# A change to a kernel

A Trainium2 kernel in raw Bass for eight cores. Each change is traced through the code before it is run; then its result is given, and at the end why.

## The inputs

From the reference program:

~~~python
kernel_name = 'mk_sandwich_d1_jaxref_1024_971cbe'
def setup_inputs(seed: int = 0):
    np.random.seed(seed)
    _w = jnp.asarray
    def _L0_attn_setup():
        import jax, jax.numpy as jnp
        import numpy as np
        B, N, D_IN, D_OUT = (4, 2048, 1024, 1024)
        key = jax.random.key(seed)
        k = jax.random.split(key, 6)
        x = jax.random.normal(k[0], (B, N, D_IN), dtype=jnp.float32)
        sc_in = 1.0 / np.sqrt(D_IN)
        sc_out = 1.0 / np.sqrt(D_OUT)
        W_spin = jax.random.uniform(k[1], (D_OUT, D_IN), jnp.float32, -sc_in, sc_in)
        b_spin = jax.random.uniform(k[2], (D_OUT,), jnp.float32, -sc_in, sc_in)
        W_global = jax.random.uniform(k[3], (D_OUT, D_OUT), jnp.float32, -sc_out, sc_out)
        W_J = jax.random.uniform(k[4], (D_OUT, D_OUT), jnp.float32, -sc_out, sc_out)
        beta = jnp.ones((1,), dtype=jnp.float32)
        return {'x': x, 'W_spin': W_spin, 'b_spin': b_spin, 'W_global': W_global, 'W_J': W_J, 'beta': beta}
    _L0_attn_in = _L0_attn_setup()
    def _L0_ffn_setup():
        import jax, jax.numpy as jnp
        import numpy as np
        DIM = 1024
        HIDDEN = 3072
        SCALE = 1.0 / 127.0
        def _dequant(w_int, dtype):
            return w_int.astype(dtype) * jnp.asarray(SCALE, dtype)
        key = jax.random.key(seed)
        k_x, k_g, k_u, k_d = jax.random.split(key, 4)
        x = jax.random.normal(k_x, (4, 2048, DIM), dtype=jnp.float32)
        w_gate = jax.random.randint(k_g, (HIDDEN, DIM), -127, 128, dtype=jnp.int32)
        w_up = jax.random.randint(k_u, (HIDDEN, DIM), -127, 128, dtype=jnp.int32)
        w_down = jax.random.randint(k_d, (DIM, HIDDEN), -127, 128, dtype=jnp.int32)
        return {'x': x, 'w_gate': w_gate, 'w_up': w_up, 'w_down': w_down}
    _L0_ffn_in = _L0_ffn_setup()
    _d = {
        "L0_attn_x": _L0_attn_in["x"],
        "L0_attn_W_spin": _L0_attn_in["W_spin"],
        "L0_attn_b_spin": _L0_attn_in["b_spin"],
        "L0_attn_W_global": _L0_attn_in["W_global"],
        "L0_attn_W_J": _L0_attn_in["W_J"],
        "L0_attn_beta": _L0_attn_in["beta"],
        "L0_ffn_w_gate": _L0_ffn_in["w_gate"],
        "L0_ffn_w_up": _L0_ffn_in["w_up"],
        "L0_ffn_w_down": _L0_ffn_in["w_down"],
    }
    _x0 = _d["L0_attn_x"]
    _d["L0_attn_x"] = jax.random.normal(jax.random.fold_in(jax.random.key(seed), 1), (4, 4096, 1024), dtype=_x0.dtype)
    del _x0
    return _d
~~~

## The kernel

This version passes the check below. Parts that the changes do not touch are left out, as marked.

~~~python
import numpy as np
from contextlib import ExitStack
import concourse.bass as bass
import concourse.mybir as mybir
from concourse.bass_utils import run_bass_kernel_spmd
F32 = mybir.dt.float32
BF16 = mybir.dt.bfloat16
I32 = mybir.dt.int32
AF = mybir.ActivationFunctionType
ALU = mybir.AluOpType
AX = mybir.AxisListType
P = 128
N = 4096
T = 2048
D = 1024
H = 3072
KC = D // P
HC = H // P
NT = N // P
NQ = T // P
NBLK = N // 512
EPS = 1e-5
INV32 = 1.0 / 32.0
INV127 = 1.0 / 127.0
RSQRT_MAGIC = float(0x5F3759DF)
KB = 1024
XSLOTS = 8
XAHEAD = 6
PHASE_A = ([("s", 0, 0), ("s", 1, 0), ("s", 0, 1), ("s", 1, 1)]
# ... lines 30 to 32 left out
DONE = {(kind, b): 4 * pos + 4 for pos, (kind, b, h) in enumerate(PHASE_A)
        if h == 1}
N_GRP = 4 * len(PHASE_A)
NPT = 8
SCALED_BY = "dadaadad"
UNITS = ([(0, 0), (0, 1), (0, 2), (1, 0), (1, 1), (1, 2), (0, 3), (1, 3)]
         + [(hb, tb) for hb in range(2, HC) for tb in range(4)])
N_UNIT = len(UNITS)
LAST_UNIT = {hb: max(n for n, u in enumerate(UNITS) if u[0] == hb)
             for hb in range(HC)}
def build_program():
    nc = bass.Bass("TRN2", target_bir_lowering=False)
    x_d = nc.dram_tensor("x", [N, D], F32, kind="ExternalInput").ap()
    wspT_d = nc.dram_tensor("wspT", [D, D], F32, kind="ExternalInput").ap()
    wjT_d = nc.dram_tensor("wjT", [D, D], F32, kind="ExternalInput").ap()
    wglT_d = nc.dram_tensor("wglT", [D, D], F32, kind="ExternalInput").ap()
    bcol_d = nc.dram_tensor("b_col", [P, KC], F32, kind="ExternalInput").ap()
    beta_d = nc.dram_tensor("beta_col", [P, 1], F32, kind="ExternalInput").ap()
    wg_d = nc.dram_tensor("wg", [HC, P, KC, P], I32, kind="ExternalInput").ap()
    wu_d = nc.dram_tensor("wu", [HC, P, KC, P], I32, kind="ExternalInput").ap()
    wdT_d = nc.dram_tensor("wdT", [H, D], I32, kind="ExternalInput").ap()
    out_d = nc.dram_tensor("out", [T, D], F32, kind="ExternalOutput").ap()
    x1_d = nc.dram_tensor("x1_sc", [T, D], F32, kind="ExternalOutput").ap()
    x_t = x_d.rearrange("(k p) d -> k p d", p=P)
    x1_t = x1_d.rearrange("(k p) d -> k p d", p=P)
    out_t = out_d.rearrange("(k p) d -> k p d", p=P)
# ... lines 59 to 61 left out
    wd_r = wdT_d.rearrange("(c p) d -> p c d", p=P)
    ctx = ExitStack()
    with ctx:
        def sem(name):
            return ctx.enter_context(nc.semaphore(name))
        def sems(name, n):
            return [sem(f"{name}{i}") for i in range(n)]
# ... lines 69 to 77 left out
        d_xn2T = sem("d_xn2T")
        d_xr = sems("d_xr", 2)
        d_x1st = sems("d_x1st", 2)
        d_gu = sems("d_gu", 3)
        d_wd = sem("d_wd")
        d_x1ld = sems("d_x1ld", 4)
        d_out = sems("d_out", 4)
        v_seq = sem("v_seq")
# ... lines 86 to 94 left out
        v_x1 = sem("v_x1")
        v_xn2 = sem("v_xn2")
        v_h = sem("v_h")
        v_var4 = sem("v_var4")
        v_c4 = sem("v_c4")
        v_o = sem("v_o")
        a_h2 = sem("a_h2")
# ... lines 102 to 106 left out
        a_exp = sem("a_exp")
        a_tanh = sem("a_tanh")
        a_silu = sem("a_silu")
        a_sd4 = sem("a_sd4")
        a_out = sem("a_out")
        p_tr = sem("p_tr")
        p_grp = sem("p_grp")
        p_g = sem("p_g")
        p_qk = sem("p_qk")
        p_pv = sem("p_pv")
        p_gate = sem("p_gate")
        p_up = sem("p_up")
        p_dn = sem("p_dn")
        l_sg = sem("l_sg")
        base = (nc.sbuf_base + 31) // 32 * 32
        def at(name, shape, dt, off):
            return nc.alloc_sbuf_tensor_at(name, shape, dt, offset=base + off)
        eT = at("eT", [P, KC, T], BF16, 0)
        xn2T = at("xn2T", [P, KC, T], BF16, 0)
        s_FM = at("s_FM", [P, KC, N], BF16, 32 * KB)
        s_tok = at("s_tok", [P, NT, D], BF16, 96 * KB)
        xs = at("xs", [P, XSLOTS, D], F32, 96 * KB)
# ... lines 129 to 141 left out
        mf_bc = at("mf_bc", [P, KC, P], BF16, 200 * KB)
        xn2 = at("xn2", [P, D], BF16, 202 * KB)
        ident = at("ident", [P, P], BF16, 202 * KB)
        wgu = at("wgu", [P, 3, 2, KC, P], BF16, 32 * KB)
        silu_b = at("silu_b", [P, 2, 512], F32, 44 * KB)
        h_act = at("h_act", [P, HC, T], BF16, 48 * KB)
        wdT = at("wdT_sb", [P, HC, D], BF16, 144 * KB)
        x1b = at("x1b", [P, 4, D], F32, 0)
        ob = at("ob", [P, 4, D], F32, 16 * KB)
        so = [204 * KB]
        def small(name, n):
            t = at(name, [P, n], F32, so[0])
            so[0] += (4 * n + 31) // 32 * 32
            return t
# ... lines 156 to 179 left out
        ps = ctx.enter_context(nc.psum_tensor("ps", [P, 8, 512], F32))
        def bank(i):
            return ps[:, i, :]
        def bank2(i):
            return ps[:, i:i + 2, :].rearrange("p a f -> p (a f)")
        def tbank(i):
            return ps[:, i, :].bitcast(BF16)
        def p_view(q):
            return S_sb[:, q, :].bitcast(BF16)[:, 0:1024]
        def scaled(k):
            e = SCALED_BY[k]
            return ({"d": v_xn, "a": a_xn}[e], SCALED_BY[:k + 1].count(e))
        ND0 = SCALED_BY.count("d")
        def pv_bank(t):
            return 6 if t < NQ - 1 else 2
        block = ctx.enter_context(nc.Block())
        def sync_prog(sp):
            def xn_transpose(k):
                b = k // 4
                sp.wait_ge(v_xn, ND0 + k - NPT + 1)
                if b >= 3:
                    sp.wait_ge(p_grp, DONE[("s", b - 3)])
                sp.dma_start_transpose(
                    out=xnT[b % 3][:, :, (k % 4) * P:(k % 4 + 1) * P],
                    in_=xn[:, k % XSLOTS, :]).then_inc(d_xnT[k % XSLOTS], 16)
# ... lines 205 to 235 left out
            for t in range(NQ + 2):
                u = t - 2
                for q in range(4):
# ... lines 239 to 247 left out
                    if q == 1 and u >= 0:
                        sp.wait_ge(v_xn2, u + 1)
                        sp.wait_ge(p_qk, 4 * (u + 1))
                        sp.dma_start_transpose(
                            out=xn2T[:, :, u * P:(u + 1) * P], in_=xn2[:]
                            ).then_inc(d_xn2T, 16)
            def x1_load(t):
                if t < 4:
                    sp.wait_ge(p_up, N_UNIT)
                    sp.wait_ge(d_x1st[t % 2], 16 * (NQ // 2))
                else:
                    sp.wait_ge(v_o, t - 3)
                sp.dma_start(out=x1b[:, t % 4, :], in_=x1_t[t]
                             ).then_inc(d_x1ld[t % 4], 16)
            for t in range(4):
                x1_load(t)
            for t in range(NQ):
                if t + 4 < NQ:
                    x1_load(t + 4)
                if t < NQ - 1:
                    sp.wait_ge(a_out, t + 1)
                    sp.dma_start(out=out_t[t], in_=ob[:, t % 4, :]
                                 ).then_inc(d_out[t % 4], 16)
            sp.wait_ge(v_o, NQ + 1)
            sp.dma_start(out=out_t[NQ - 1][:, 512:D], in_=ob[:, 3, 512:D]
                         ).then_inc(d_out[3], 16)
            for i in range(4):
                sp.wait_ge(d_out[i], 16 * (NQ // 4) + (16 if i == 3 else 0))
            for i in range(2):
                sp.wait_ge(d_x1st[i], 16 * (NQ // 2))
        def pool_prog(gp):
            gp.dma_start(out=b_col[:], in_=bcol_d).then_inc(d_small, 16)
# ... lines 280 to 301 left out
                             ).then_inc(d_wgl, 16)
            for t in range(2):
                gp.dma_start(out=xr[:, t, :], in_=x_t[t]).then_inc(d_xr[t], 16)
            gp.wait_ge(v_g, 1)
            for t in range(1, NQ + 2):
                if t - 1 < NQ:
                    gp.wait_ge(d_stok[(t - 1) // 8], 128)
                    if t >= 2:
                        gp.wait_ge(a_tanh, t - 1)
                    gp.tensor_tensor(out=sg[:], in0=s_tok[:, t - 1, :],
                                     in1=g_bc[:], op=ALU.add
                                     ).then_inc(l_sg, 1)
                if t == NQ:
                    gp.wait_ge(p_qk, 4 * NQ)
                    gp.wait_ge(d_pT[3], 16 * NQ)
                    for hb in range(3):
                        gp.dma_start(out=wgu[:, hb, 0], in_=wg_d[hb]
                                     ).then_inc(d_gu[hb], 16)
                        gp.dma_start(out=wgu[:, hb, 1], in_=wu_d[hb]
                                     ).then_inc(d_gu[hb], 16)
                u = t - 2
                if u >= 0:
                    gp.wait_ge(v_x1, u + 1)
                    gp.dma_start(out=x1_t[u], in_=xr[:, u % 2, :]
                                 ).then_inc(d_x1st[u % 2], 16)
                    if t < NQ:
                        gp.wait_ge(d_x1st[t % 2], 16 * (t // 2))
                        gp.wait_ge(v_xn2, u + 1)
                        gp.dma_start(out=xr[:, t % 2, :], in_=x_t[t]
                                     ).then_inc(d_xr[t % 2], 16)
            gp.wait_ge(a_tanh, NQ)
            for hb in range(3, HC):
                gp.wait_ge(p_up, LAST_UNIT[hb - 3] + 1)
                gp.dma_start(out=wgu[:, hb % 3, 0], in_=wg_d[hb]
                             ).then_inc(d_gu[hb % 3], 16)
                gp.dma_start(out=wgu[:, hb % 3, 1], in_=wu_d[hb]
                             ).then_inc(d_gu[hb % 3], 16)
                if 6 <= hb < 18 and hb % 2 == 0:
                    i = (hb - 6) // 2
                    gp.dma_start(out=wdT[:, 4 * i:4 * i + 4, :],
                                 in_=wd_r[:, 4 * i:4 * i + 4, :]
                                 ).then_inc(d_wd, 16)
        def pe_prog(pe):
            def tile_transposes(k):
                pe.wait_ge(*scaled(k))
                for j in range(KC):
                    tr = pe.transpose(tbank(k)[:, j * P:(j + 1) * P],
                                      xn[:, k, j * P:(j + 1) * P], ident[:])
                tr.then_inc(p_tr, 1)
# ... lines 351 to 353 left out
            for pos, (kind, b, h) in enumerate(PHASE_A):
                w = wspT if kind == "s" else wjT
                b0 = 4 * (pos % 2)
                def moving(i):
                    if kind == "s":
                        return xnT[b % 3][:, i, :]
                    return s_FM[:, i, b * 512:(b + 1) * 512]
# ... lines 361 to 387 left out
                for c in range(4):
# ... lines 389 to 391 left out
                    for i in range(KC):
                        mm = pe.matmul(bank(b0 + c), w[:, i, o:o + P],
                                       moving(i), start=(i == 0),
                                       stop=(i == KC - 1))
                    mm.then_inc(p_grp, 1)
            def scores(t):
                for q in range(4):
                    n = 4 * t + q
                    slot = n % 3
                    if n < 3:
                        pe.wait_ge(a_ev, N_GRP - 8 + 2 * slot + 2)
                    else:
                        pe.wait_ge(v_sev, n - 2)
                    for half in range(2):
                        m0 = q * 1024 + half * 512
                        for j in range(KC):
                            mm = pe.matmul(bank(2 * slot + half),
                                           eT[:, j, t * P:(t + 1) * P],
                                           s_FM[:, j, m0:m0 + 512],
                                           start=(j == 0), stop=(j == KC - 1))
                    mm.then_inc(p_qk, 1)
            def values(t):
                for q in range(4):
                    if t == 0:
                        pe.wait_ge(d_stok[q], 128)
                        if q == 0:
                            pe.wait_ge(v_g, 1)
                    elif q == 0 and t < NQ - 1:
                        pe.wait_ge(v_z, t)
                    elif q == 0:
                        pe.wait_ge(v_sev, 4 * NQ)
                    pe.wait_ge(d_pT[q], 16 * (t + 1))
                    for nb in range(2):
                        for m in range(8 * q, 8 * q + 8):
                            mm = pe.matmul(bank(pv_bank(t) + nb), pT[:, m, :],
                                           s_tok[:, m, nb * 512:(nb + 1) * 512],
                                           start=(m == 0), stop=(m == NT - 1))
                    mm.then_inc(p_pv, 1)
# ... lines 430 to 433 left out
            for nb in range(2):
                for j in range(KC):
                    mm = pe.matmul(bank(6 + nb), mf_bc[:, j, :],
                                   wglT[:, j, nb * 512:(nb + 1) * 512],
                                   start=(j == 0), stop=(j == KC - 1))
            mm.then_inc(p_g, 1)
            for t in range(1, NQ):
                scores(t)
                values(t - 1)
            values(NQ - 1)
            for n, (hb, tb) in enumerate(UNITS):
                pe.wait_ge(d_gu[hb % 3], 32 * (hb // 3 + 1))
                pe.wait_ge(d_xn2T, 16 * (4 * tb + 4))
                if n < 2:
                    pe.wait_ge(v_sev, 4 * NQ)
                elif n < 4:
                    pe.wait_ge(v_z, NQ)
                else:
                    pe.wait_ge(a_silu, n - 3)
                for j in range(KC):
                    mm = pe.matmul(bank(n % 4), wgu[:, hb % 3, 0, j, :],
                                   xn2T[:, j, tb * 512:(tb + 1) * 512],
                                   start=(j == 0), stop=(j == KC - 1))
                mm.then_inc(p_gate, 1)
                if n >= 4:
                    pe.wait_ge(v_h, n - 3)
                for j in range(KC):
                    mm = pe.matmul(bank(4 + n % 4), wgu[:, hb % 3, 1, j, :],
                                   xn2T[:, j, tb * 512:(tb + 1) * 512],
                                   start=(j == 0), stop=(j == KC - 1))
                mm.then_inc(p_up, 1)
            pe.wait_ge(d_wd, 16 * 6)
            for t in range(NQ):
                slot = t % 4
                if t % 4 == 0:
                    pe.wait_ge(v_h, N_UNIT - 4 + t // 4 + 1)
                if t == 0:
                    pe.wait_ge(a_silu, N_UNIT - 2)
                elif t == 1:
                    pe.wait_ge(a_silu, N_UNIT)
                elif t == 2:
                    pe.wait_ge(v_h, N_UNIT - 2)
                elif t == 3:
                    pe.wait_ge(v_h, N_UNIT)
                else:
                    pe.wait_ge(v_o, t - 3)
                for nb in range(2):
                    for c in range(HC):
                        mm = pe.matmul(bank(2 * slot + nb),
                                       h_act[:, c, t * P:(t + 1) * P],
                                       wdT[:, c, nb * 512:(nb + 1) * 512],
                                       start=(c == 0), stop=(c == HC - 1))
                    mm.then_inc(p_dn, 1)
        def act_prog(s):
            for k in range(XSLOTS):
# ... lines 489 to 493 left out
            def xnT_copy(k):
                s.wait_ge(p_tr, k + 1)
                s.copy(out=xnT[k // 4][:, :, (k % 4) * P:(k % 4 + 1) * P],
                       in_=tbank(k).rearrange("p (j f) -> p j f", f=P)
                       ).then_inc(a_xnT, 1)
            def sqrt0(k):
                s.wait_ge(v_var0, k + 1)
                s.activation(out=sd0[:, k:k + 1],
                             in_=mv0[:, 2 * k + 1:2 * k + 2],
                             func=AF.Sqrt, bias=eps_col[:]).then_inc(a_sd0, 1)
# ... lines 504 to 516 left out
            for pos, (kind, b, h) in enumerate(PHASE_A):
                for c4_ in range(4):
# ... lines 519 to 526 left out
                                                    c * NBLK + b + 1]
                                     ).then_inc(a_ev, 1)
                    else:
                        s.copy(out=eT[:, c, b * 512:(b + 1) * 512],
                               in_=src).then_inc(a_ev, 1)
            for t in range(NQ + 2):
                u = t - 2
# ... lines 534 to 548 left out
            for n in range(N_UNIT):
                s.wait_ge(p_gate, n + 1)
                if n == 0:
                    s.wait_ge(p_qk, 4 * NQ)
                if n >= 2:
                    s.wait_ge(v_h, n - 1)
                s.activation(out=silu_b[:, n % 2, :], in_=bank(n % 4),
                             func=AF.Silu).then_inc(a_silu, 1)
            for t in range(NQ):
                par = t % 2
                s.wait_ge(v_var4, t + 1)
                if t >= 2:
                    s.wait_ge(v_o, t - 1)
                s.activation(out=sd4[:, par:par + 1],
                             in_=mv4[:, 2 * par + 1:2 * par + 2],
                             func=AF.Sqrt, bias=eps_col[:]).then_inc(a_sd4, 1)
                f1 = D if t < NQ - 1 else 512
                s.wait_ge(v_c4, t + 1)
                if t == NQ - 1:
                    s.wait_ge(d_out[3], 16 * (NQ // 4 - 1))
                    s.activation(out=ob[:, 3, 512:D], in_=bank(7),
                                 func=AF.Identity, bias=c4[:, par:par + 1],
                                 scale=r4[:, par:par + 1]).then_inc(a_h2, 1)
                s.wait_ge(v_o, t + 1)
                s.activation(out=ob[:, t % 4, 0:f1], in_=ob[:, t % 4, 0:f1],
                             func=AF.Identity, bias=c4[:, par:par + 1],
                             scale=1.0).then_inc(a_out, 1)
            s.wait_ge(a_out, NQ)
            s.dma_start(out=out_t[NQ - 1][:, 0:512], in_=ob[:, 3, 0:512]
                        ).then_inc(d_out[3], 16)
        def vec_prog(v):
            seq = [0]
            def mark(i):
                i.then_inc(v_seq, 1)
                seq[0] += 1
            def settle():
                v.wait_ge(v_seq, seq[0])
# ... lines 586 to 689 left out
            def row_max(t):
                v.wait_ge(v_sev, 4 * t + 4)
                v.tensor_reduce(out=nmx[:, t % 2:t % 2 + 1],
                                in_=mx[:, 4 * (t % 2):4 * (t % 2) + 4],
                                op=ALU.max, axis=AX.X, negate=True
                                ).then_inc(v_nmax, 1)
# ... lines 696 to 719 left out
            def ln1_stats(u):
                v.wait_ge(a_tanh, u + 1)
                stats(a_bf, 0)
# ... lines 723 to 734 left out
            def ln2_stats(u):
                v.wait_ge(v_x1, u + 1)
                stats(xr[:, u % 2, :], 12)
            def ln2_apply(u):
                rsqrt(nw[:, 9:10], mv[:, 3:4], 127.0 * 127.0, 1)
                if u >= 1:
                    v.wait_ge(d_xn2T, 16 * u)
                v.tensor_scalar(out=xn2[:], in0=xr[:, u % 2, :],
                                scalar1=mv[:, 2:3], scalar2=nw[:, 9:10],
                                op0=ALU.subtract, op1=ALU.mult
                                ).then_inc(v_xn2, 1)
            def h_mul(n):
                hb, tb = UNITS[n]
                v.wait_ge(a_silu, n + 1)
                v.wait_ge(p_up, n + 1)
                v.scalar_tensor_tensor(
                    out=h_act[:, hb, tb * 512:(tb + 1) * 512],
                    in0=silu_b[:, n % 2, :], scalar=INV127,
                    in1=bank(4 + n % 4), op0=ALU.mult, op1=ALU.mult
                    ).then_inc(v_h, 1)
            for t in range(NQ + 1):
                u = t - 2
# ... lines 757 to 785 left out
            ln2_stats(u)
            h_mul(1)
            ln2_apply(u)
            for n in range(2, N_UNIT):
                h_mul(n)
            for t in range(NQ):
                par = t % 2
                slot = t % 4
                o = 24 * par
                v.wait_ge(p_dn, 2 * t + 1)
                v.bn_stats(out=st6[:, o:o + 6], in_=bank(2 * slot))
                v.wait_ge(p_dn, 2 * t + 2)
                mark(v.bn_stats(out=st6[:, o + 6:o + 12],
                                in_=bank(2 * slot + 1)))
                settle()
# ... lines 801 to 813 left out
                v.scalar_tensor_tensor(out=c4[:, par:par + 1],
                                       in0=r4[:, par:par + 1],
                                       scalar=nm4[:, par:par + 1],
                                       in1=c1[:, t:t + 1], op0=ALU.mult,
                                       op1=ALU.add).then_inc(v_c4, 1)
                v.wait_ge(d_x1ld[slot], 16 * (t // 4 + 1))
                if t >= 4:
                    v.wait_ge(d_out[slot], 16 * (t // 4))
                f1 = D if t < NQ - 1 else 512
                v.scalar_tensor_tensor(out=ob[:, slot, 0:f1],
                                       in0=bank2(2 * slot)[:, 0:f1],
                                       scalar=r4[:, par:par + 1],
                                       in1=x1b[:, slot, 0:f1],
                                       op0=ALU.mult, op1=ALU.add
                                       ).then_inc(v_o, 1)
            v.wait_ge(a_h2, 1)
            v.tensor_tensor(out=ob[:, 3, 512:D], in0=ob[:, 3, 512:D],
                            in1=x1b[:, 3, 512:D], op=ALU.add
                            ).then_inc(v_o, 1)
        block.sync(sync_prog)
# ... lines 834 to 838 left out
_NC_CACHE = None
def _get_nc():
    global _NC_CACHE
    if _NC_CACHE is None:
        _NC_CACHE = build_program()
    return _NC_CACHE
# ... lines 845 to 863 left out
    wdT = np.ascontiguousarray(wd.T)
# ... lines 865 to 885 left out
~~~

## The check

Each version is built for the chip and then run in the instruction-level simulator with its race detector on. The run must end, and the outputs must be finite and agree with the reference within bounds. A version can fail by a data race, a semaphore race, a deadlock, NaN or inf, wrong values, a read of memory that it has not written, or a refusal by the build. The simulator fills memory that was never written with NaN and refuses most reads of bytes that still belong to an earlier tile.

## Change 1, to the kernel above

~~~diff
--- before.py
+++ after.py
@@ -35,11 +35,16 @@
 N_GRP = 4 * len(PHASE_A)
 NPT = 8
 SCALED_BY = "dadaadad"
-UNITS = ([(0, 0), (0, 1), (0, 2), (1, 0), (1, 1), (1, 2), (0, 3), (1, 3)]
-         + [(hb, tb) for hb in range(2, HC) for tb in range(4)])
+UNITS = [(0, 0), (1, 0), (0, 1), (1, 1), (0, 2), (1, 2), (0, 3), (1, 3)]
 N_UNIT = len(UNITS)
-LAST_UNIT = {hb: max(n for n, u in enumerate(UNITS) if u[0] == hb)
-             for hb in range(HC)}
+NPAIR = HC // 2
+STEPS = [(p_, q_) for p_ in range(1, NPAIR) for q_ in range(2)]
+N_STEP = len(STEPS)
+PRODUCTS = [(1, 0), (1, 1), (4, 0), (3, 0), (4, 1), (3, 1), (5, 0), (2, 0),
+            (5, 1), (2, 1), (7, 0), (6, 0), (7, 1), (6, 1)]
+NP = len(PRODUCTS)
+def product_done(it, m, gu):
+    return NP * it + PRODUCTS.index((m, gu)) + 1
 def build_program():
     nc = bass.Bass("TRN2", target_bir_lowering=False)
     x_d = nc.dram_tensor("x", [N, D], F32, kind="ExternalInput").ap()
@@ -78,8 +83,8 @@
         d_xn2T = sem("d_xn2T")
         d_xr = sems("d_xr", 2)
         d_x1st = sems("d_x1st", 2)
-        d_gu = sems("d_gu", 3)
-        d_wd = sem("d_wd")
+        d_gu = [sems("d_gu0_", 2), sems("d_gu1_", 2)]
+        d_wd = sems("d_wd", HC)
         d_x1ld = sems("d_x1ld", 4)
         d_out = sems("d_out", 4)
         v_seq = sem("v_seq")
@@ -95,6 +100,10 @@
         v_x1 = sem("v_x1")
         v_xn2 = sem("v_xn2")
         v_h = sem("v_h")
+        v_u = sem("v_u")
+        v_ws = sem("v_ws")
+        v_c = sem("v_c")
+        v_hs = sem("v_hs")
         v_var4 = sem("v_var4")
         v_c4 = sem("v_c4")
         v_o = sem("v_o")
@@ -107,6 +116,8 @@
         a_exp = sem("a_exp")
         a_tanh = sem("a_tanh")
         a_silu = sem("a_silu")
+        a_cp = sem("a_cp")
+        a_sl = sem("a_sl")
         a_sd4 = sem("a_sd4")
         a_out = sem("a_out")
         p_tr = sem("p_tr")
@@ -116,13 +127,18 @@
         p_pv = sem("p_pv")
         p_gate = sem("p_gate")
         p_up = sem("p_up")
+        p_m = sem("p_m")
         p_dn = sem("p_dn")
         l_sg = sem("l_sg")
+        l_ws = sem("l_ws")
+        l_e = sem("l_e")
         base = (nc.sbuf_base + 31) // 32 * 32
         def at(name, shape, dt, off):
             return nc.alloc_sbuf_tensor_at(name, shape, dt, offset=base + off)
-        eT = at("eT", [P, KC, T], BF16, 0)
-        xn2T = at("xn2T", [P, KC, T], BF16, 0)
+        eT = [at("eT_0", [P, KC, 1024], BF16, 0),
+              at("eT_1", [P, KC, 1024], BF16, 16 * KB)]
+        xn2T = [at("xn2T_0", [P, KC, 1024], BF16, 0),
+                at("xn2T_1", [P, KC, 1024], BF16, 16 * KB)]
         s_FM = at("s_FM", [P, KC, N], BF16, 32 * KB)
         s_tok = at("s_tok", [P, NT, D], BF16, 96 * KB)
         xs = at("xs", [P, XSLOTS, D], F32, 96 * KB)
@@ -142,12 +158,27 @@
         mf_bc = at("mf_bc", [P, KC, P], BF16, 200 * KB)
         xn2 = at("xn2", [P, D], BF16, 202 * KB)
         ident = at("ident", [P, P], BF16, 202 * KB)
-        wgu = at("wgu", [P, 3, 2, KC, P], BF16, 32 * KB)
-        silu_b = at("silu_b", [P, 2, 512], F32, 44 * KB)
-        h_act = at("h_act", [P, HC, T], BF16, 48 * KB)
-        wdT = at("wdT_sb", [P, HC, D], BF16, 144 * KB)
-        x1b = at("x1b", [P, 4, D], F32, 0)
-        ob = at("ob", [P, 4, D], F32, 16 * KB)
+        u_x = [at("u_x0", [P, 3, 4, 512], BF16, 32 * KB),
+               at("u_x1", [P, 3, 4, 512], BF16, 44 * KB)]
+        wraw = [at("wraw0", [P, 2, 2, 1024], BF16, 56 * KB),
+                at("wraw1", [P, 2, 2, 1024], BF16, 70 * KB)]
+        wsum = [at("wsum0", [P, 2, 3, 512], BF16, 64 * KB),
+                at("wsum1", [P, 2, 3, 512], BF16, 78 * KB)]
+        tmp = [at(f"tmp{i}", [P, 512], F32, (84 + 2 * i) * KB)
+               for i in range(6)]
+        t_m1, t_14, t_13 = tmp[0:2], tmp[2:4], tmp[4:6]
+        silu_b = tmp[0:2]
+        h_act = at("h_act", [P, HC, T], BF16, 96 * KB)
+        x1b = at("x1b", [P, 4, D], F32, 16 * KB)
+        ob = [at(f"ob{i}", [P, D], F32, o * KB)
+              for i, o in enumerate((47, 51, 70, 74))]
+        wd_home = ([192 + 2 * i for i in range(6)]
+                   + [56 + 2 * i for i in range(7)]
+                   + [2 * i for i in range(8)]
+                   + [32 + 2 * i for i in range(3)])
+        wdT = [at(f"wdT{c}", [P, D], BF16, wd_home[c] * KB)
+               for c in range(HC)]
+        WD_EARLY, WD_MID = 6, 13
         so = [204 * KB]
         def small(name, n):
             t = at(name, [P, n], F32, so[0])
@@ -184,6 +215,21 @@
             return ps[:, i:i + 2, :].rearrange("p a f -> p (a f)")
         def tbank(i):
             return ps[:, i, :].bitcast(BF16)
+        def tokens(tiles, t):
+            return tiles[t // 8], slice((t % 8) * P, (t % 8 + 1) * P)
+        def w_operand(s_, gu, m):
+            raw, ext = wraw[s_], wsum[s_]
+            return {1: ext[:, gu, 0, :], 2: ext[:, gu, 1, :],
+                    3: raw[:, gu, 0, 0:512], 4: raw[:, gu, 1, 512:1024],
+                    5: ext[:, gu, 2, :], 6: raw[:, gu, 1, 0:512],
+                    7: raw[:, gu, 0, 512:1024]}[m]
+        def x_operand(q, m):
+            xt, u = xn2T[q], u_x[q]
+            return {1: u[:, 0], 2: xt[:, 0:4, 0:512], 3: xt[:, 0:4, 512:1024],
+                    4: xt[:, 4:8, 0:512], 5: xt[:, 4:8, 512:1024],
+                    6: u[:, 1], 7: u[:, 2]}[m]
+        def step_bank(it, gu, w):
+            return 4 * (it % 2) + 2 * gu + w
         def p_view(q):
             return S_sb[:, q, :].bitcast(BF16)[:, 0:1024]
         def scaled(k):
@@ -248,12 +294,13 @@
                     if q == 1 and u >= 0:
                         sp.wait_ge(v_xn2, u + 1)
                         sp.wait_ge(p_qk, 4 * (u + 1))
+                        xt, cols = tokens(xn2T, u)
                         sp.dma_start_transpose(
-                            out=xn2T[:, :, u * P:(u + 1) * P], in_=xn2[:]
+                            out=xt[:, :, cols], in_=xn2[:]
                             ).then_inc(d_xn2T, 16)
             def x1_load(t):
                 if t < 4:
-                    sp.wait_ge(p_up, N_UNIT)
+                    sp.wait_ge(p_m, NP * N_STEP)
                     sp.wait_ge(d_x1st[t % 2], 16 * (NQ // 2))
                 else:
                     sp.wait_ge(v_o, t - 3)
@@ -266,10 +313,10 @@
                     x1_load(t + 4)
                 if t < NQ - 1:
                     sp.wait_ge(a_out, t + 1)
-                    sp.dma_start(out=out_t[t], in_=ob[:, t % 4, :]
+                    sp.dma_start(out=out_t[t], in_=ob[t % 4][:]
                                  ).then_inc(d_out[t % 4], 16)
             sp.wait_ge(v_o, NQ + 1)
-            sp.dma_start(out=out_t[NQ - 1][:, 512:D], in_=ob[:, 3, 512:D]
+            sp.dma_start(out=out_t[NQ - 1][:, 512:D], in_=ob[3][:, 512:D]
                          ).then_inc(d_out[3], 16)
             for i in range(4):
                 sp.wait_ge(d_out[i], 16 * (NQ // 4) + (16 if i == 3 else 0))
@@ -302,6 +349,32 @@
                              ).then_inc(d_wgl, 16)
             for t in range(2):
                 gp.dma_start(out=xr[:, t, :], in_=x_t[t]).then_inc(d_xr[t], 16)
+            def load_pair(p_):
+                s_ = p_ % 2
+                for i in range(2):
+                    for gu, w_d in enumerate((wg_d, wu_d)):
+                        gp.dma_start(
+                            out=wraw[s_][:, gu, i, :].rearrange(
+                                "p (k f) -> p k f", f=P),
+                            in_=w_d[2 * p_ + i]).then_inc(d_gu[s_][i], 16)
+            def load_wd(c):
+                gp.dma_start(out=wdT[c][:], in_=wd_r[:, c, :]
+                             ).then_inc(d_wd[c], 16)
+            def weight_sum(p_, i):
+                s_ = p_ % 2
+                raw, ext = wraw[s_], wsum[s_]
+                a11, a12 = raw[:, :, 0, 0:512], raw[:, :, 0, 512:1024]
+                a21, a22 = raw[:, :, 1, 0:512], raw[:, :, 1, 512:1024]
+                if i == 0:
+                    for h in range(2):
+                        gp.wait_ge(d_gu[s_][h], 32 * (p_ // 2 + 1))
+                    gp.tensor_tensor(out=ext[:, :, 0, :], in0=a11, in1=a22,
+                                     op=ALU.add).then_inc(l_ws, 1)
+                    return
+                gp.wait_ge(v_ws, 2 * p_)
+                out, sub = ((a12, a22), (a21, a11))[i - 1]
+                gp.tensor_tensor(out=out, in0=out, in1=sub, op=ALU.subtract
+                                 ).then_inc(l_ws, 1)
             gp.wait_ge(v_g, 1)
             for t in range(1, NQ + 2):
                 if t - 1 < NQ:
@@ -314,11 +387,8 @@
                 if t == NQ:
                     gp.wait_ge(p_qk, 4 * NQ)
                     gp.wait_ge(d_pT[3], 16 * NQ)
-                    for hb in range(3):
-                        gp.dma_start(out=wgu[:, hb, 0], in_=wg_d[hb]
-                                     ).then_inc(d_gu[hb], 16)
-                        gp.dma_start(out=wgu[:, hb, 1], in_=wu_d[hb]
-                                     ).then_inc(d_gu[hb], 16)
+                    load_pair(0)
+                    load_pair(1)
                 u = t - 2
                 if u >= 0:
                     gp.wait_ge(v_x1, u + 1)
@@ -329,18 +399,45 @@
                         gp.wait_ge(v_xn2, u + 1)
                         gp.dma_start(out=xr[:, t % 2, :], in_=x_t[t]
                                      ).then_inc(d_xr[t % 2], 16)
-            gp.wait_ge(a_tanh, NQ)
-            for hb in range(3, HC):
-                gp.wait_ge(p_up, LAST_UNIT[hb - 3] + 1)
-                gp.dma_start(out=wgu[:, hb % 3, 0], in_=wg_d[hb]
-                             ).then_inc(d_gu[hb % 3], 16)
-                gp.dma_start(out=wgu[:, hb % 3, 1], in_=wu_d[hb]
-                             ).then_inc(d_gu[hb % 3], 16)
-                if 6 <= hb < 18 and hb % 2 == 0:
-                    i = (hb - 6) // 2
-                    gp.dma_start(out=wdT[:, 4 * i:4 * i + 4, :],
-                                 in_=wd_r[:, 4 * i:4 * i + 4, :]
-                                 ).then_inc(d_wd, 16)
+            for i in range(3):
+                weight_sum(1, i)
+            for it, (p_, q) in enumerate(STEPS):
+                nxt = p_ + 1
+                if q == 0 and nxt < NPAIR:
+                    if p_ == 1:
+                        gp.wait_ge(p_up, N_UNIT)
+                    else:
+                        gp.wait_ge(p_m, NP * it)
+                    load_pair(nxt)
+                if (p_, q) == (3, 1):
+                    gp.wait_ge(d_x1st[0], 16 * (NQ // 2))
+                    gp.wait_ge(d_x1st[1], 16 * (NQ // 2))
+                    gp.wait_ge(d_xn2T, 16 * NQ)
+                    for c in range(WD_EARLY):
+                        load_wd(c)
+                if (p_, q) == (NPAIR - 1, 0):
+                    gp.wait_ge(p_m, NP * it)
+                    for c in range(WD_EARLY, WD_MID):
+                        load_wd(c)
+                if (p_, q) == (NPAIR - 1, 1):
+                    gp.wait_ge(p_m, NP * it)
+                    for c in range(WD_MID, HC):
+                        load_wd(c)
+                for gu in range(2):
+                    gp.wait_ge(a_cp, 8 * it + 5 + 2 * gu)
+                    gp.tensor_tensor(out=t_14[gu][:], in0=t_14[gu][:],
+                                     in1=t_m1[gu][:], op=ALU.subtract
+                                     ).then_inc(l_e, 1)
+                    gp.wait_ge(a_cp, 8 * it + 6 + 2 * gu)
+                    gp.wait_ge(l_e, 4 * it + 2 * gu + 1)
+                    gp.tensor_tensor(out=t_13[gu][:], in0=t_13[gu][:],
+                                     in1=t_14[gu][:], op=ALU.add
+                                     ).then_inc(l_e, 1)
+                if nxt < NPAIR and q == 0:
+                    weight_sum(nxt, 0)
+                elif nxt < NPAIR:
+                    weight_sum(nxt, 1)
+                    weight_sum(nxt, 2)
         def pe_prog(pe):
             def tile_transposes(k):
                 pe.wait_ge(*scaled(k))
@@ -395,6 +492,7 @@
                                        stop=(i == KC - 1))
                     mm.then_inc(p_grp, 1)
             def scores(t):
+                e_t, cols = tokens(eT, t)
                 for q in range(4):
                     n = 4 * t + q
                     slot = n % 3
@@ -406,7 +504,7 @@
                         m0 = q * 1024 + half * 512
                         for j in range(KC):
                             mm = pe.matmul(bank(2 * slot + half),
-                                           eT[:, j, t * P:(t + 1) * P],
+                                           e_t[:, j, cols],
                                            s_FM[:, j, m0:m0 + 512],
                                            start=(j == 0), stop=(j == KC - 1))
                     mm.then_inc(p_qk, 1)
@@ -442,7 +540,8 @@
                 values(t - 1)
             values(NQ - 1)
             for n, (hb, tb) in enumerate(UNITS):
-                pe.wait_ge(d_gu[hb % 3], 32 * (hb // 3 + 1))
+                xt = xn2T[tb // 2][:, :, (tb % 2) * 512:(tb % 2 + 1) * 512]
+                pe.wait_ge(d_gu[0][hb], 32)
                 pe.wait_ge(d_xn2T, 16 * (4 * tb + 4))
                 if n < 2:
                     pe.wait_ge(v_sev, 4 * NQ)
@@ -451,38 +550,90 @@
                 else:
                     pe.wait_ge(a_silu, n - 3)
                 for j in range(KC):
-                    mm = pe.matmul(bank(n % 4), wgu[:, hb % 3, 0, j, :],
-                                   xn2T[:, j, tb * 512:(tb + 1) * 512],
+                    mm = pe.matmul(bank(n % 4),
+                                   wraw[0][:, 0, hb, j * P:(j + 1) * P],
+                                   xt[:, j, :],
                                    start=(j == 0), stop=(j == KC - 1))
                 mm.then_inc(p_gate, 1)
                 if n >= 4:
                     pe.wait_ge(v_h, n - 3)
                 for j in range(KC):
-                    mm = pe.matmul(bank(4 + n % 4), wgu[:, hb % 3, 1, j, :],
-                                   xn2T[:, j, tb * 512:(tb + 1) * 512],
+                    mm = pe.matmul(bank(4 + n % 4),
+                                   wraw[0][:, 1, hb, j * P:(j + 1) * P],
+                                   xt[:, j, :],
                                    start=(j == 0), stop=(j == KC - 1))
                 mm.then_inc(p_up, 1)
-            pe.wait_ge(d_wd, 16 * 6)
-            for t in range(NQ):
-                slot = t % 4
-                if t % 4 == 0:
-                    pe.wait_ge(v_h, N_UNIT - 4 + t // 4 + 1)
-                if t == 0:
-                    pe.wait_ge(a_silu, N_UNIT - 2)
-                elif t == 1:
-                    pe.wait_ge(a_silu, N_UNIT)
-                elif t == 2:
-                    pe.wait_ge(v_h, N_UNIT - 2)
-                elif t == 3:
-                    pe.wait_ge(v_h, N_UNIT)
-                else:
+            for it, (p_, q) in enumerate(STEPS):
+                s_ = p_ % 2
+                for m, gu in PRODUCTS:
+                    if m == 1 and gu == 0:
+                        for h in range(2):
+                            pe.wait_ge(d_gu[s_][h], 32 * (p_ // 2 + 1))
+                        pe.wait_ge(l_ws, 3 * p_ - 2)
+                        if p_ == 1:
+                            pe.wait_ge(v_u, 5 * q + 5)
+                    if m == 1:
+                        if it >= 2 and gu == 0:
+                            pe.wait_ge(a_sl, 4 * (it - 2) + 3)
+                        elif it >= 2:
+                            pe.wait_ge(v_hs, 4 * (it - 2) + 3)
+                        elif it == 1:
+                            pe.wait_ge(v_h, N_UNIT)
+                        else:
+                            pe.wait_ge(a_silu, (5, 7)[gu])
+                    elif m == 4:
+                        pe.wait_ge(a_cp, 8 * it + 1 + 2 * gu)
+                    elif m == 3:
+                        pe.wait_ge(a_cp, 8 * it + 2 + 2 * gu)
+                    elif m == 5:
+                        pe.wait_ge(a_cp, 8 * it + 5 + 2 * gu)
+                        pe.wait_ge(v_ws, 2 * p_)
+                    elif m == 2:
+                        pe.wait_ge(a_cp, 8 * it + 6 + 2 * gu)
+                    elif m == 7:
+                        pe.wait_ge(v_c, 4 * it + 1 + 2 * gu)
+                        pe.wait_ge(l_ws, 3 * p_ - 1)
+                    else:
+                        pe.wait_ge(v_c, 4 * it + 2 + 2 * gu)
+                        pe.wait_ge(l_ws, 3 * p_)
+                    w, xo = w_operand(s_, gu, m), x_operand(q, m)
+                    dst = bank(step_bank(it, gu, 0 if m in (1, 4, 5, 7)
+                                         else 1))
+                    for j in range(4):
+                        if m == 1:
+                            mm = pe.matmul(dst, w[:, j * P:(j + 1) * P],
+                                           xo[:, j, :], start=(j == 0),
+                                           stop=(j == 3))
+                        else:
+                            mm = pe.matmul(dst, w[:, j * P:(j + 1) * P],
+                                           xo[:, j, :], start=False,
+                                           stop=(j == 3),
+                                           skip_group_check=True)
+                    mm.then_inc(p_m, 1)
+            def down(t, nb, c):
+                return pe.matmul(bank(2 * (t % 4) + nb),
+                                 h_act[:, c, t * P:(t + 1) * P],
+                                 wdT[c][:, nb * 512:(nb + 1) * 512],
+                                 start=(c == 0), stop=(c == HC - 1))
+            pe.wait_ge(v_h, N_UNIT)
+            pe.wait_ge(a_sl, 4 * (N_STEP - 1))
+            pe.wait_ge(v_hs, 4 * (N_STEP - 1))
+            for c in range(HC):
+                pe.wait_ge(d_wd[c], 16)
+                for t in range(2):
+                    for nb in range(2):
+                        mm = down(t, nb, c)
+                        if c == HC - 1:
+                            mm.then_inc(p_dn, 1)
+            for t in range(2, NQ):
+                if t == 2:
+                    pe.wait_ge(a_sl, 4 * N_STEP)
+                    pe.wait_ge(v_hs, 4 * N_STEP)
+                elif t >= 4:
                     pe.wait_ge(v_o, t - 3)
                 for nb in range(2):
                     for c in range(HC):
-                        mm = pe.matmul(bank(2 * slot + nb),
-                                       h_act[:, c, t * P:(t + 1) * P],
-                                       wdT[:, c, nb * 512:(nb + 1) * 512],
-                                       start=(c == 0), stop=(c == HC - 1))
+                        mm = down(t, nb, c)
                     mm.then_inc(p_dn, 1)
         def act_prog(s):
             for k in range(XSLOTS):
@@ -527,7 +678,8 @@
                                                     c * NBLK + b + 1]
                                      ).then_inc(a_ev, 1)
                     else:
-                        s.copy(out=eT[:, c, b * 512:(b + 1) * 512],
+                        s.copy(out=eT[b // 2][:, c, (b % 2) * 512:
+                                              (b % 2 + 1) * 512],
                                in_=src).then_inc(a_ev, 1)
             for t in range(NQ + 2):
                 u = t - 2
@@ -552,8 +704,45 @@
                     s.wait_ge(p_qk, 4 * NQ)
                 if n >= 2:
                     s.wait_ge(v_h, n - 1)
-                s.activation(out=silu_b[:, n % 2, :], in_=bank(n % 4),
+                s.activation(out=silu_b[n % 2][:], in_=bank(n % 4),
                              func=AF.Silu).then_inc(a_silu, 1)
+            for it in range(N_STEP):
+                n0 = 8 * it
+                zg, wg_, zu, wu_ = [bank(step_bank(it, gu, w))
+                                    for gu in range(2) for w in range(2)]
+                s.wait_ge(p_m, product_done(it, 1, 0))
+                if it == 1:
+                    s.wait_ge(v_h, N_UNIT)
+                s.copy(out=wg_, in_=zg).then_inc(a_cp, 1)
+                s.wait_ge(a_cp, n0 + 1)
+                if it == 0:
+                    s.wait_ge(v_h, N_UNIT)
+                else:
+                    s.wait_ge(v_hs, 4 * it - 1)
+                s.copy(out=t_m1[0][:], in_=wg_).then_inc(a_cp, 1)
+                s.wait_ge(p_m, product_done(it, 1, 1))
+                if it >= 2:
+                    s.wait_ge(v_hs, 4 * (it - 1))
+                s.copy(out=wu_, in_=zu).then_inc(a_cp, 1)
+                s.wait_ge(a_cp, n0 + 3)
+                if it >= 1:
+                    s.wait_ge(v_hs, 4 * it)
+                s.copy(out=t_m1[1][:], in_=wu_).then_inc(a_cp, 1)
+                for gu, (z, w) in enumerate(((zg, wg_), (zu, wu_))):
+                    s.wait_ge(p_m, product_done(it, 4, gu))
+                    s.copy(out=t_14[gu][:], in_=z).then_inc(a_cp, 1)
+                    s.wait_ge(p_m, product_done(it, 3, gu))
+                    s.copy(out=t_13[gu][:], in_=w).then_inc(a_cp, 1)
+                for i, t_ in enumerate((t_14[0], t_13[0])):
+                    s.wait_ge(v_c, 4 * it + i + 1)
+                    s.activation(out=t_[:], in_=t_[:], func=AF.Silu
+                                 ).then_inc(a_sl, 1)
+                for i, (t_, z, m) in enumerate(((t_m1[0], zg, 7),
+                                                (t_m1[1], wg_, 6))):
+                    s.wait_ge(p_m, product_done(it, m, 0))
+                    s.wait_ge(l_e, 4 * it + 2 * i + 1)
+                    s.activation(out=t_[:], in_=z, func=AF.Silu
+                                 ).then_inc(a_sl, 1)
             for t in range(NQ):
                 par = t % 2
                 s.wait_ge(v_var4, t + 1)
@@ -566,15 +755,15 @@
                 s.wait_ge(v_c4, t + 1)
                 if t == NQ - 1:
                     s.wait_ge(d_out[3], 16 * (NQ // 4 - 1))
-                    s.activation(out=ob[:, 3, 512:D], in_=bank(7),
+                    s.activation(out=ob[3][:, 512:D], in_=bank(7),
                                  func=AF.Identity, bias=c4[:, par:par + 1],
                                  scale=r4[:, par:par + 1]).then_inc(a_h2, 1)
                 s.wait_ge(v_o, t + 1)
-                s.activation(out=ob[:, t % 4, 0:f1], in_=ob[:, t % 4, 0:f1],
+                s.activation(out=ob[t % 4][:, 0:f1], in_=ob[t % 4][:, 0:f1],
                              func=AF.Identity, bias=c4[:, par:par + 1],
                              scale=1.0).then_inc(a_out, 1)
             s.wait_ge(a_out, NQ)
-            s.dma_start(out=out_t[NQ - 1][:, 0:512], in_=ob[:, 3, 0:512]
+            s.dma_start(out=out_t[NQ - 1][:, 0:512], in_=ob[3][:, 0:512]
                         ).then_inc(d_out[3], 16)
         def vec_prog(v):
             seq = [0]
@@ -749,7 +938,7 @@
                 v.wait_ge(p_up, n + 1)
                 v.scalar_tensor_tensor(
                     out=h_act[:, hb, tb * 512:(tb + 1) * 512],
-                    in0=silu_b[:, n % 2, :], scalar=INV127,
+                    in0=silu_b[n % 2][:], scalar=INV127,
                     in1=bank(4 + n % 4), op0=ALU.mult, op1=ALU.mult
                     ).then_inc(v_h, 1)
             for t in range(NQ + 1):
@@ -786,15 +975,85 @@
             ln2_stats(u)
             h_mul(1)
             ln2_apply(u)
-            for n in range(2, N_UNIT):
-                h_mul(n)
+            def x_sum(q, i):
+                xt, u_ = xn2T[q], u_x[q]
+                b11, b12 = xt[:, 0:4, 0:512], xt[:, 0:4, 512:1024]
+                b21, b22 = xt[:, 4:8, 0:512], xt[:, 4:8, 512:1024]
+                v.wait_ge(d_xn2T, 16 * (8 * q + 8))
+                if i >= 3:
+                    v.wait_ge(p_up, 4 * q + 4)
+                out, in0, in1, op = ((u_[:, 0], b11, b22, ALU.add),
+                                     (u_[:, 1], b11, b12, ALU.add),
+                                     (u_[:, 2], b21, b22, ALU.add),
+                                     (b21, b21, b11, ALU.subtract),
+                                     (b12, b12, b22, ALU.subtract))[i]
+                v.tensor_tensor(out=out, in0=in0, in1=in1, op=op
+                                ).then_inc(v_u, 1)
+            def weight_sums(p_):
+                s_ = p_ % 2
+                for h in range(2):
+                    v.wait_ge(d_gu[s_][h], 32 * (p_ // 2 + 1))
+                for i, h in ((1, 1), (2, 0)):
+                    v.scalar_tensor_tensor(
+                        out=wsum[s_][:, :, i, :],
+                        in0=wraw[s_][:, :, h, 0:512], scalar=-1.0,
+                        in1=wraw[s_][:, :, h, 512:1024],
+                        op0=ALU.mult, op1=ALU.subtract).then_inc(v_ws, 1)
+            v.wait_ge(p_qk, 4 * NQ)
+            h_mul(2)
+            x_sum(0, 0)
+            h_mul(3)
+            x_sum(0, 1)
+            h_mul(4)
+            x_sum(0, 2)
+            weight_sums(1)
+            h_mul(5)
+            x_sum(0, 3)
+            h_mul(6)
+            x_sum(0, 4)
+            h_mul(7)
+            v.wait_ge(v_u, 5)
+            for i in range(5):
+                x_sum(1, i)
+            def hidden(it, h, tb, gate, up):
+                p_, q = STEPS[it]
+                v.scalar_tensor_tensor(
+                    out=h_act[:, 2 * p_ + h,
+                              (2 * q + tb) * 512:(2 * q + tb + 1) * 512],
+                    in0=gate, scalar=INV127, in1=up, op0=ALU.mult,
+                    op1=ALU.mult).then_inc(v_hs, 1)
+            for it, (p_, q) in enumerate(STEPS):
+                for gu in range(2):
+                    v.wait_ge(l_e, 4 * it + 2 * gu + 2)
+                    v.wait_ge(p_m, product_done(it, 5, gu))
+                    v.tensor_tensor(out=t_14[gu][:], in0=t_13[gu][:],
+                                    in1=bank(step_bank(it, gu, 0)),
+                                    op=ALU.subtract).then_inc(v_c, 1)
+                    v.wait_ge(p_m, product_done(it, 2, gu))
+                    v.wait_ge(v_c, 4 * it + 2 * gu + 1)
+                    v.tensor_tensor(out=t_13[gu][:], in0=t_13[gu][:],
+                                    in1=bank(step_bank(it, gu, 1)),
+                                    op=ALU.subtract).then_inc(v_c, 1)
+                v.wait_ge(v_c, 4 * it + 4)
+                v.wait_ge(a_sl, 4 * it + 1)
+                hidden(it, 0, 1, t_14[0][:], t_14[1][:])
+                v.wait_ge(a_sl, 4 * it + 2)
+                hidden(it, 1, 0, t_13[0][:], t_13[1][:])
+                v.wait_ge(a_sl, 4 * it + 3)
+                v.wait_ge(p_m, product_done(it, 7, 1))
+                hidden(it, 0, 0, t_m1[0][:], bank(step_bank(it, 1, 0)))
+                v.wait_ge(a_sl, 4 * it + 4)
+                v.wait_ge(p_m, product_done(it, 6, 1))
+                hidden(it, 1, 1, t_m1[1][:], bank(step_bank(it, 1, 1)))
+                if q == 0 and p_ + 1 < NPAIR:
+                    weight_sums(p_ + 1)
             for t in range(NQ):
                 par = t % 2
                 slot = t % 4
                 o = 24 * par
-                v.wait_ge(p_dn, 2 * t + 1)
+                v.wait_ge(p_dn, 4 if t < 2 else 2 * t + 1)
                 v.bn_stats(out=st6[:, o:o + 6], in_=bank(2 * slot))
-                v.wait_ge(p_dn, 2 * t + 2)
+                v.wait_ge(p_dn, 4 if t < 2 else 2 * t + 2)
                 mark(v.bn_stats(out=st6[:, o + 6:o + 12],
                                 in_=bank(2 * slot + 1)))
                 settle()
@@ -820,14 +1079,14 @@
                 if t >= 4:
                     v.wait_ge(d_out[slot], 16 * (t // 4))
                 f1 = D if t < NQ - 1 else 512
-                v.scalar_tensor_tensor(out=ob[:, slot, 0:f1],
+                v.scalar_tensor_tensor(out=ob[slot][:, 0:f1],
                                        in0=bank2(2 * slot)[:, 0:f1],
                                        scalar=r4[:, par:par + 1],
                                        in1=x1b[:, slot, 0:f1],
                                        op0=ALU.mult, op1=ALU.add
                                        ).then_inc(v_o, 1)
             v.wait_ge(a_h2, 1)
-            v.tensor_tensor(out=ob[:, 3, 512:D], in0=ob[:, 3, 512:D],
+            v.tensor_tensor(out=ob[3][:, 512:D], in0=ob[3][:, 512:D],
                             in1=x1b[:, 3, 512:D], op=ALU.add
                             ).then_inc(v_o, 1)
         block.sync(sync_prog)
~~~

### Trace

1. The diff, hunk by hunk.
 - Constants: `UNITS` shrinks to 8; `STEPS` has 22 entries; `PRODUCTS` has 14; `LAST_UNIT` goes.
 - Semaphores: `d_gu` becomes 2x2 and `d_wd` 24. New: `v_u`, `v_ws`, `v_c`, `v_hs`, `a_cp`, `a_sl`, `p_m`, `l_ws`, `l_e`.
 - SBUF: `eT` and `xn2T` split in two. `u_x`, `wraw`, `wsum`, `tmp` lie in 32–96 KB, `h_act` at 96 KB. `wdT` is 24 tiles, `x1b` is at 16 KB and `ob` is four tiles.
 - Helpers: `tokens`, `w_operand`, `x_operand`, `step_bank`.
 - Sync: transpose target, `x1_load` wait, `ob` names.
 - Pool: `load_pair`, `load_wd`, `weight_sum`, the step loop.
 - PE: unit operands, step products, `down`.
 - ACT: `eT` target, `silu_b`, step copies and silus.
 - Vector: `x_sum`, `weight_sums`, `hidden`, the `p_dn` waits.

2. Placement in KB.
 - `xn2T` 0–16 and 16–32; `u_x` 32–44 and 44–56 (3·4·512·2 B = 12 KB each).
 - `wraw0` 56–64, `wsum0` 64–70, `wraw1` 70–78, `wsum1` 78–84, `tmp` 84–96.
 - `h_act` is 24·2048·2 B = 96 KB, at 96–192.
 - `wd_home` has 6+7+8+3 = 24 entries, covering 192–204, 56–70, 0–16 and 32–38.
 - `ob` takes 47–51, 51–55, 70–74 and 74–78. `x1b` takes 16–32.
 No two simultaneously live tiles overlap by address alone. The reuses need ordering, tested below.

3. Is `s_FM` (32–96) finished when overwritten? Pool waits `p_qk, 4 * NQ` before `load_pair(0)`. ACT waits it at n=0 before writing `silu_b`. Vector waits it before `x_sum(0, 0)`. Closed.

4. Is `s_tok` finished when `h_mul(0)` writes at 96 KB? `h_mul` waits `p_up, n + 1`, and PE issues the units after `values(NQ - 1)`; the Trainium skill's TensorE page says matmuls complete in program order. Pool reads tiles 0–15 for `sg`; units touch only 96–104 KB, tiles 0–3, and `ln1_stats` waits `a_tanh`, which reaches 16. Lines of ACT that tie `a_tanh` to `l_sg` are left out. Pool's own loop ends before any `l_e`, so later writes are ordered in any case.

5. `eT` against `xn2T`: both split at token 1024. Tile u goes to half u//8, columns (u%8)·128, the same bytes as `eT` tile u. `p_qk, 4 * (u + 1)` closes it.

6. Loads. `d_gu[s][i]` gains 32 per pair. Pair 0 gives 32 on `d_gu[0]`, pair 1 gives 32 on `d_gu[1]`, pair 2 gives 64; the waits use `32 * (p_ // 2 + 1)`, so 32 for p=1, 64 for p=2 and 3, 192 for p=11. Pair 2 overwrites `wraw0` after `p_up, 8`. Pair 3 (it=2) follows `p_m, 28`, so pair 1's products are done. Those products required `v_ws` 2 and `l_ws` 3, so the readers on Vector and Pool are done too. No waiter for the old value remains.

7. Algebra, with a_ij the hidden-block by K-half pieces and b_ij the K-half by token-half pieces.
 - Product 1: (a11+a22)(b11+b22). 4: a22(b21−b11). 3: a11(b12−b22).
 - 5: −(a11+a12)b22. 2: −(a21+a22)b11. 7: (a12−a22)(b21+b22). 6: (a21−a11)(b11+b12).
 - Write M5 and M2 for the unsigned products. After 1, 4, 5, z = M1+M4−M5; after 7 it is C11.
 - w = M1+M3−M2; after 6 it is C22.
 - Pool: `t_14` = (M1+M4)−M1 = M4; `t_13` = M1+M3+M4.
 - Vector: `t_14 = t_13 − z` = M3+M5 = C12; `t_13 = t_13 − w` = M4+M2 = C21.
 `hidden` stores C12 at (0,1), C21 at (1,0), C11 at (0,0), C22 at (1,1). All four places are right.

8. Are in-place operands spoiled for another product? `x_sum` 3 writes b21 and 4 writes b12; both come after sums 1 and 2, which read them, in Vector's program. They wait `p_up, 4 * q + 4`: 4 for q=0, and units 0–3 are exactly token blocks 0 and 1. `weight_sum` changes a12 and a21 only after `v_ws, 2 * p_`; products 3 and 4 use unmodified a11 and a22. Integer sums stay within ±254, exact in bf16. Token sums round once more to bf16, roughly the size of the roundings already there.

9. Product 3 accumulates with `start=False` onto w, which ACT filled through `s.copy(out=wg_, in_=zg)`. Is the written-bit set there? The Trainium skill's PSUM page says ACT writes neither set nor clear bits, and accumulation needs the bit set. For it=0, banks 1 and 3 were last started by gate units 5 and 7, full 512 columns; for it=1, banks 5 and 7 by up units 5 and 7. Later w banks see only `start=False`, and a start in bank z clears only bank z. Bits stay set, so M1+M3 forms at every step.

10. Bank hand-offs. it=0 product 1: banks 0 and 2 wait `a_silu` 5 and 7, the silus of units 4 and 6. it=1: `v_h` 8 covers banks 4–7. it=2: bank 0 waits `a_sl` 3, bank 2 waits `v_hs` 3. ACT's copy to w: bank 5 at it=1 waits `v_h` 8; `wu_` at it=2 waits `v_hs` 4, the fourth `hidden` of it=0. Products 4, 3, 5, 2 wait `a_cp` 1, 2, 5, 6 (gu=1: 3, 4, 7, 8), matching ACT's eight copies. Products 7 and 6 wait `v_c` 1–4. No bank is shared by two engines at once.

11. `tmp` reuse. `t_m1[0]` is overwritten at `v_hs, 4 * it - 1`, its last `hidden`; `t_m1[1]`, `t_14`, `t_13` after `v_hs, 4 * it`. The final silus wait `l_e` 1 and 3, Pool's reads of `t_m1`. The same-engine read after write is guarded by `a_cp, n0 + 1` on ACT, `l_e` on Pool and `v_c` on Vector.

12. Could the queues cycle? For pair 2, `weight_sum(2, 0)` and `weight_sums(2)` run at the end of (1,0), the other two sums at the end of (1,1); PE needs `l_ws` 4, `v_ws` 4, then `l_ws` 5 and 6. Pool at it=21 waits `p_m` 294, which needs nothing later from Pool. Counts finish at `p_m` 308, `a_cp` 176, `v_hs` 88, `l_ws` 33. No cycle.

13. Late weights. At (3,1) tiles 0–5 follow `d_x1st` and `d_xn2T, 16 * NQ`; `mf_bc` and `ident` are long consumed, and the tensors in 192–200 are declared in left-out lines. At it=20, `p_m` 280 frees pair 10's 56–70. At it=21, `p_m` 294 frees `xn2T_0` and `u_x0`. `x1b` waits `p_m` 308; `ob` follows `p_dn`.

14. Down phase: tokens t=0,1 use banks 0–3 after `a_sl` and `v_hs` 84, step 20 complete, including hb 22 and 23 for those tokens. Four groups interleave, one per bank. `p_dn` reaches 4, matching Vector's wait; t=2 waits 88 and Vector then waits 5 and 6. t≥4 uses `v_o, t - 3`.

15. Operand legality: Pool operands are all SBUF; each Vector instruction has at most one PSUM input; ACT writes PSUM in fp32. Pool issues the int32-to-bf16 casts. Closed.

16. Nothing printed fails. The riskiest access is `start=False` onto ACT-written w, closed by the units' earlier full-bank `start` and by `a_cp, 8 * it + 2 + 2 * gu`. The remaining doubt lies in left-out placements and the tolerance for the extra bf16 rounding. The forecast is a pass.

Verdict before the run: it passes the check (chance of passing: 82 in 100).

### Result

The version passed the check. It also gave the right result on a Trainium2 chip.

## Why change 1 passed

A near version failed with a semaphore race:

~~~text
SemaphoreRace: PE (I-4365) waits for semaphore $147 d_gu0 >= 32, which can be met by Pool (I-764) (incremented it to 16), Pool (I-765) (incremented it to 32) and also by Pool (I-766) (incremented it to 48), Pool (I-767) (incremented it to 64): on hardware the wait may pass after either.
~~~

From that version to this one:

~~~diff
--- before.py
+++ after.py
@@ -84,5 +84,5 @@
         d_xr = sems("d_xr", 2)
         d_x1st = sems("d_x1st", 2)
-        d_gu = sems("d_gu", 2)
+        d_gu = [sems("d_gu0_", 2), sems("d_gu1_", 2)]
         d_wd = sems("d_wd", HC)
         d_x1ld = sems("d_x1ld", 4)
@@ -357,5 +357,5 @@
                             out=wraw[s_][:, gu, i, :].rearrange(
                                 "p (k f) -> p k f", f=P),
-                            in_=w_d[2 * p_ + i]).then_inc(d_gu[s_], 16)
+                            in_=w_d[2 * p_ + i]).then_inc(d_gu[s_][i], 16)
             def load_wd(c):
                 gp.dma_start(out=wdT[c][:], in_=wd_r[:, c, :]
@@ -367,5 +367,6 @@
                 a21, a22 = raw[:, :, 1, 0:512], raw[:, :, 1, 512:1024]
                 if i == 0:
-                    gp.wait_ge(d_gu[s_], 64 * (p_ // 2 + 1))
+                    for h in range(2):
+                        gp.wait_ge(d_gu[s_][h], 32 * (p_ // 2 + 1))
                     gp.tensor_tensor(out=ext[:, :, 0, :], in0=a11, in1=a22,
                                      op=ALU.add).then_inc(l_ws, 1)
@@ -541,5 +542,5 @@
             for n, (hb, tb) in enumerate(UNITS):
                 xt = xn2T[tb // 2][:, :, (tb % 2) * 512:(tb % 2 + 1) * 512]
-                pe.wait_ge(d_gu[0], 32 * (hb + 1))
+                pe.wait_ge(d_gu[0][hb], 32)
                 pe.wait_ge(d_xn2T, 16 * (4 * tb + 4))
                 if n < 2:
@@ -567,5 +568,6 @@
                 for m, gu in PRODUCTS:
                     if m == 1 and gu == 0:
-                        pe.wait_ge(d_gu[s_], 64 * (p_ // 2 + 1))
+                        for h in range(2):
+                            pe.wait_ge(d_gu[s_][h], 32 * (p_ // 2 + 1))
                         pe.wait_ge(l_ws, 3 * p_ - 2)
                         if p_ == 1:
@@ -990,5 +992,6 @@
             def weight_sums(p_):
                 s_ = p_ % 2
-                v.wait_ge(d_gu[s_], 64 * (p_ // 2 + 1))
+                for h in range(2):
+                    v.wait_ge(d_gu[s_][h], 32 * (p_ // 2 + 1))
                 for i, h in ((1, 1), (2, 0)):
                     v.scalar_tensor_tensor(
~~~

The easiest place to break is the first wait for weights. `load_pair(0)` issues four DMAs with no wait between them: gate and up for block 0, then gate and up for block 1. PE wants only block 0 for unit 0.

The near version counted all four on one semaphore and waited `32 * (hb + 1)`. Its message says `d_gu0 >= 32` can be met by I-764 and I-765, but also by I-766 and I-767. The first two are the block-0 loads in issue order, the last two the block-1 loads.

The deciding rule is in the Trainium skill's DMA page and agrees with the message: DMAs in flight together finish independently, and a shared semaphore can fill from the later one. A count of 32 then does not prove that block 0 has landed.

Here `.then_inc(d_gu[s_][i], 16)` with `pe.wait_ge(d_gu[0][hb], 32)` gives each block its own semaphore, and 32 needs both of its loads. The next loads on it, pair 2, come after `gp.wait_ge(p_up, N_UNIT)`, which is 8, by when PE has passed its pair-0 waits. The kernel before the change was protected by one semaphore per slot, `d_gu[hb % 3]`.

The near version's behaviour on a chip was not run.

The trace in hindsight. The forecast was right. Step 6 decided the weight loads: 32 per pair on each `d_gu[s][i]`, waits of 32, 64 and up to 192, and pair 2 held until `p_up` 8. It did not say why one shared semaphore for both blocks would fail, although all four pair-0 loads are in flight together. Steps 9 and 10 closed the accumulation onto banks that ACT filled. Steps 4 and 13 rested partly on left-out lines. Step 12 followed only a few waits before it denied a cycle. The runs settle step 16's doubts about placement and the extra bf16 rounding for these inputs, and the chip result supports step 9's account of the written bits.

To carry over. When a change regroups DMA loads, check for each wait below the full total of loads in flight on its semaphore whether a later load could supply the count; if so, give each separately awaited group its own semaphore, reused only by loads ordered after its waits or after the increments that those waits count.
